# Attention layers: the scalar engine builds the masked queries for both layers, one query semaphore counted per head pair replaces the key semaphore, and a keys-only buffer replaces `qkT`

A Trainium2 kernel in raw Bass, reviewed for correctness before it was run.

## The reference

~~~python
import numpy as np
import jax
import jax.numpy as jnp
def _softmax(x, axis=-1):
    return jax.nn.softmax(x, axis=axis)
def _gelu(x):
    return jax.nn.gelu(x, approximate=True)
def _silu(x):
    return jax.nn.silu(x)
def _sigmoid(x):
    return jax.nn.sigmoid(x)
def _layernorm(x, axis=-1, eps=1e-05):
    m = jnp.mean(x, axis=axis, keepdims=True)
    v = jnp.var(x, axis=axis, keepdims=True)
    return (x - m) / jnp.sqrt(v + eps)
def _scatter_add(tgt, idx, src, axis=0):
    return tgt.at[idx].add(src)
def _segment_sum(src, seg, n):
    return jax.ops.segment_sum(src, seg, n)
kernel_name = 'mk_recurrent_d2_jaxref_r8_484435'
def setup_inputs(seed: int=0):
    np.random.seed(seed)
    _w = jnp.asarray
    def _L0_attn_setup():
        import jax, jax.numpy as jnp
        import numpy as np
        import math
        D_MODEL = 128
        N_HEADS = 16
        D_HEAD = D_MODEL // N_HEADS
        WINDOW = 32
        SCALE = 1.0 / math.sqrt(D_HEAD)
        def _window_mask(seq_len: int) -> jnp.ndarray:
            i = jnp.arange(seq_len)[:, None]
            j = jnp.arange(seq_len)[None, :]
            allowed = (j <= i) & (j > i - WINDOW)
            return jnp.where(allowed, 0.0, -jnp.inf).astype(jnp.float32)
        key = jax.random.key(seed)
        kx, kqkv, kout = jax.random.split(key, 3)
        x = jax.random.normal(kx, (2, 256, D_MODEL), dtype=jnp.float32)
        lim_qkv = math.sqrt(6.0 / (D_MODEL + 3 * D_MODEL))
        W_qkv = jax.random.uniform(kqkv, (D_MODEL, 3 * D_MODEL), dtype=jnp.float32, minval=-lim_qkv, maxval=lim_qkv)
        lim_out = math.sqrt(6.0 / (D_MODEL + D_MODEL))
        W_out = jax.random.uniform(kout, (D_MODEL, D_MODEL), dtype=jnp.float32, minval=-lim_out, maxval=lim_out)
        return {'x': x, 'W_qkv': W_qkv, 'W_out': W_out}
    _L0_attn_in = _L0_attn_setup()
    def _L0_ffn_setup():
        import jax, jax.numpy as jnp
        import numpy as np
        CAPACITY_FACTOR = 1.25
        key = jax.random.key(seed)
        k1, k2, k3, k4 = jax.random.split(key, 4)
        B, T, D, F, E = (4, 512, 128, 512, 8)
        s = 0.02
        return {'x': jax.random.normal(k1, (B, T, D), dtype=jnp.float32), 'wg': jax.random.normal(k2, (D, E), dtype=jnp.float32) * s, 'W1': jax.random.normal(k3, (E, D, F), dtype=jnp.float32) * s, 'b1': jnp.zeros((E, F), dtype=jnp.float32), 'W2': jax.random.normal(k4, (E, F, D), dtype=jnp.float32) * s, 'b2': jnp.zeros((E, D), dtype=jnp.float32)}
    _L0_ffn_in = _L0_ffn_setup()
    def _L1_attn_setup():
        import jax, jax.numpy as jnp
        import numpy as np
        import math
        DIM = 128
        HEADS = 16
        HEAD_DIM = DIM // HEADS
        key = jax.random.key(seed)
        ks = jax.random.split(key, 7)
        b, n = (2, 256)
        scale = 1.0 / math.sqrt(DIM)
        x = jax.random.normal(ks[0], (b, n, DIM), dtype=jnp.float32)
        Wq = jax.random.normal(ks[1], (DIM, DIM), dtype=jnp.float32) * scale
        Wk = jax.random.normal(ks[2], (DIM, DIM), dtype=jnp.float32) * scale
        Wv = jax.random.normal(ks[3], (DIM, DIM), dtype=jnp.float32) * scale
        Wo = jax.random.normal(ks[4], (DIM, DIM), dtype=jnp.float32) * scale
        bo = jnp.zeros((DIM,), dtype=jnp.float32)
        denom_bias = jnp.zeros((1, HEADS, 1, 1), dtype=jnp.float32)
        return {'x': x, 'Wq': Wq, 'Wk': Wk, 'Wv': Wv, 'Wo': Wo, 'bo': bo, 'denom_bias': denom_bias}
    _L1_attn_in = _L1_attn_setup()
    def _L1_ffn_setup():
        import jax, jax.numpy as jnp
        import numpy as np
        B, S, DIM = (4, 512, 128)
        BASE_COUPLING = 0.1
        NUM_CYCLES = 3
        def _gelu(x):
            return jax.nn.gelu(x, approximate=False)
        def _coupling_net(h, w1, b1, w2, b2, w3, b3, w4, b4):
            h = _gelu(h @ w1 + b1)
            h = _gelu(h @ w2 + b2)
            h = _gelu(h @ w3 + b3)
            return jax.nn.sigmoid(h @ w4 + b4)
        def _global_net(h, w1, b1, w2, b2, w3, b3):
            h = _gelu(h @ w1 + b1)
            h = _gelu(h @ w2 + b2)
            return jax.nn.sigmoid(h @ w3 + b3)
        def _twist(x):
            o_r, o_i, p_r, p_i = jnp.split(x, 4, axis=-1)
            return jnp.concatenate([p_r, -p_i, -o_r, o_i], axis=-1)
        key = jax.random.key(seed)
        ks = jax.random.split(key, 9)
        d = DIM
        def w(k, fan_in, fan_out):
            return jax.random.normal(k, (fan_in, fan_out), dtype=jnp.float32) / np.sqrt(fan_in).astype(np.float32)
        inp = {'x': jax.random.normal(ks[0], (B, S, d), dtype=jnp.float32)}
        cn_dims = [(d, d), (d, d // 2), (d // 2, d // 4), (d // 4, 1)]
        for i, (a, b) in enumerate(cn_dims):
            inp[f'cn_w{i + 1}'] = w(ks[1 + i], a, b)
            inp[f'cn_b{i + 1}'] = jnp.zeros((b,), dtype=jnp.float32)
        gc_dims = [(d, d // 2), (d // 2, d // 4), (d // 4, 1)]
        for i, (a, b) in enumerate(gc_dims):
            inp[f'gc_w{i + 1}'] = w(ks[5 + i], a, b)
            inp[f'gc_b{i + 1}'] = jnp.zeros((b,), dtype=jnp.float32)
        inp['adaptive_range'] = jnp.full((1,), 0.2, dtype=jnp.float32)
        return inp
    _L1_ffn_in = _L1_ffn_setup()
    _d = {'L0_attn_x': _L0_attn_in['x'], 'L0_attn_W_qkv': _L0_attn_in['W_qkv'], 'L0_attn_W_out': _L0_attn_in['W_out'], 'L0_ffn_wg': _L0_ffn_in['wg'], 'L0_ffn_W1': _L0_ffn_in['W1'], 'L0_ffn_b1': _L0_ffn_in['b1'], 'L0_ffn_W2': _L0_ffn_in['W2'], 'L0_ffn_b2': _L0_ffn_in['b2'], 'L1_attn_Wq': _L1_attn_in['Wq'], 'L1_attn_Wk': _L1_attn_in['Wk'], 'L1_attn_Wv': _L1_attn_in['Wv'], 'L1_attn_Wo': _L1_attn_in['Wo'], 'L1_attn_bo': _L1_attn_in['bo'], 'L1_attn_denom_bias': _L1_attn_in['denom_bias'], 'L1_ffn_cn_w1': _L1_ffn_in['cn_w1'], 'L1_ffn_cn_b1': _L1_ffn_in['cn_b1'], 'L1_ffn_cn_w2': _L1_ffn_in['cn_w2'], 'L1_ffn_cn_b2': _L1_ffn_in['cn_b2'], 'L1_ffn_cn_w3': _L1_ffn_in['cn_w3'], 'L1_ffn_cn_b3': _L1_ffn_in['cn_b3'], 'L1_ffn_cn_w4': _L1_ffn_in['cn_w4'], 'L1_ffn_cn_b4': _L1_ffn_in['cn_b4'], 'L1_ffn_gc_w1': _L1_ffn_in['gc_w1'], 'L1_ffn_gc_b1': _L1_ffn_in['gc_b1'], 'L1_ffn_gc_w2': _L1_ffn_in['gc_w2'], 'L1_ffn_gc_b2': _L1_ffn_in['gc_b2'], 'L1_ffn_gc_w3': _L1_ffn_in['gc_w3'], 'L1_ffn_gc_b3': _L1_ffn_in['gc_b3'], 'L1_ffn_adaptive_range': _L1_ffn_in['adaptive_range']}
    _x0 = _d['L0_attn_x']
    _d['L0_attn_x'] = jax.random.normal(jax.random.fold_in(jax.random.key(seed), 1), (16, 256, 128), dtype=_x0.dtype)
    del _x0
    return _d
def reference(L0_attn_x, L0_attn_W_qkv, L0_attn_W_out, L0_ffn_wg, L0_ffn_W1, L0_ffn_b1, L0_ffn_W2, L0_ffn_b2, L1_attn_Wq, L1_attn_Wk, L1_attn_Wv, L1_attn_Wo, L1_attn_bo, L1_attn_denom_bias, L1_ffn_cn_w1, L1_ffn_cn_b1, L1_ffn_cn_w2, L1_ffn_cn_b2, L1_ffn_cn_w3, L1_ffn_cn_b3, L1_ffn_cn_w4, L1_ffn_cn_b4, L1_ffn_gc_w1, L1_ffn_gc_b1, L1_ffn_gc_w2, L1_ffn_gc_b2, L1_ffn_gc_w3, L1_ffn_gc_b3, L1_ffn_adaptive_range):
    def _L0_attn_ref(x, W_qkv, W_out):
        import jax, jax.numpy as jnp
        import numpy as np
        import math
        D_MODEL = 128
        N_HEADS = 16
        D_HEAD = D_MODEL // N_HEADS
        WINDOW = 32
        SCALE = 1.0 / math.sqrt(D_HEAD)
        def _window_mask(seq_len: int) -> jnp.ndarray:
            i = jnp.arange(seq_len)[:, None]
            j = jnp.arange(seq_len)[None, :]
            allowed = (j <= i) & (j > i - WINDOW)
            return jnp.where(allowed, 0.0, -jnp.inf).astype(jnp.float32)
        B, S, _ = x.shape
        qkv = x @ W_qkv
        qkv = qkv.reshape(B, S, 3, N_HEADS, D_HEAD)
        qkv = jnp.transpose(qkv, (2, 0, 3, 1, 4))
        q, k, v = (qkv[0], qkv[1], qkv[2])
        scores = jnp.einsum('bhsd,bhtd->bhst', q, k) * SCALE
        scores = scores + _window_mask(S)[None, None]
        weights = jax.nn.softmax(scores, axis=-1)
        out = jnp.einsum('bhst,bhtd->bhsd', weights, v)
        out = jnp.transpose(out, (0, 2, 1, 3)).reshape(B, S, D_MODEL)
        return out @ W_out
    def _L0_ffn_ref(x, wg, W1, b1, W2, b2):
        import jax, jax.numpy as jnp
        import numpy as np
        CAPACITY_FACTOR = 1.25
        B, T, D = x.shape
        E = wg.shape[1]
        N = B * T
        capacity = int(N / E * CAPACITY_FACTOR) + 1
        xf = x.reshape(N, D)
        logits = xf @ wg
        scores = jax.nn.softmax(logits, axis=-1)
        top1 = jnp.argmax(scores, axis=-1)
        combine_w = jnp.take_along_axis(scores, top1[:, None], axis=1)[:, 0]
        oh = jax.nn.one_hot(top1, E, dtype=jnp.int32)
        rank = jnp.take_along_axis(jnp.cumsum(oh, axis=0), top1[:, None], axis=1)[:, 0] - 1
        valid = rank < capacity
        trash = E * capacity
        slot = jnp.where(valid, top1 * capacity + rank, trash)
        buf = jnp.zeros((E * capacity + 1, D), dtype=x.dtype).at[slot].set(xf)
        eb = buf[:E * capacity].reshape(E, capacity, D)
        h = jax.nn.gelu(jnp.einsum('ecd,edf->ecf', eb, W1) + b1[:, None, :], approximate=False)
        y = jnp.einsum('ecf,efd->ecd', h, W2) + b2[:, None, :]
        yf = y.reshape(E * capacity, D)
        gathered = yf[jnp.minimum(slot, E * capacity - 1)]
        out_flat = jnp.where(valid[:, None], gathered, 0.0) * combine_w[:, None]
        return out_flat.reshape(B, T, D)
    def _L1_attn_ref(x, Wq, Wk, Wv, Wo, bo, denom_bias):
        import jax, jax.numpy as jnp
        import numpy as np
        import math
        DIM = 128
        HEADS = 16
        HEAD_DIM = DIM // HEADS
        b, n, d = x.shape
        h, hd = (HEADS, HEAD_DIM)
        def split_heads(t):
            return t.reshape(b, n, h, hd).transpose(0, 2, 1, 3)
        q = split_heads(x @ Wq.T)
        k = split_heads(x @ Wk.T)
        v = split_heads(x @ Wv.T)
        sim = jnp.einsum('bhid,bhjd->bhij', q, k) / math.sqrt(hd)
        causal_mask = jnp.triu(jnp.ones((n, n), dtype=bool), k=1)
        neg = -jnp.finfo(sim.dtype).max
        sim = jnp.where(causal_mask, neg, sim)
        sim_max = jnp.max(sim, axis=-1, keepdims=True)
        exp_sim = jnp.exp(sim - sim_max)
        denom = jnp.sum(exp_sim, axis=-1, keepdims=True) + jnp.exp(denom_bias)
        attn = exp_sim / denom
        out = jnp.einsum('bhij,bhjd->bhid', attn, v)
        out = out.transpose(0, 2, 1, 3).reshape(b, n, d)
        return out @ Wo.T + bo
    def _L1_ffn_ref(x, cn_w1, cn_b1, cn_w2, cn_b2, cn_w3, cn_b3, cn_w4, cn_b4, gc_w1, gc_b1, gc_w2, gc_b2, gc_w3, gc_b3, adaptive_range):
        import jax, jax.numpy as jnp
        import numpy as np
        B, S, DIM = (4, 512, 128)
        BASE_COUPLING = 0.1
        NUM_CYCLES = 3
        def _gelu(x):
            return jax.nn.gelu(x, approximate=False)
        def _coupling_net(h, w1, b1, w2, b2, w3, b3, w4, b4):
            h = _gelu(h @ w1 + b1)
            h = _gelu(h @ w2 + b2)
            h = _gelu(h @ w3 + b3)
            return jax.nn.sigmoid(h @ w4 + b4)
        def _global_net(h, w1, b1, w2, b2, w3, b3):
            h = _gelu(h @ w1 + b1)
            h = _gelu(h @ w2 + b2)
            return jax.nn.sigmoid(h @ w3 + b3)
        def _twist(x):
            o_r, o_i, p_r, p_i = jnp.split(x, 4, axis=-1)
            return jnp.concatenate([p_r, -p_i, -o_r, o_i], axis=-1)
        global_context = x.mean(axis=1, keepdims=True)
        gf = _global_net(global_context, gc_w1, gc_b1, gc_w2, gc_b2, gc_w3, gc_b3)
        out = x
        for _ in range(NUM_CYCLES):
            tf = _coupling_net(out, cn_w1, cn_b1, cn_w2, cn_b2, cn_w3, cn_b3, cn_w4, cn_b4)
            combined = 0.7 * gf + 0.3 * tf
            coupling = BASE_COUPLING + adaptive_range * (combined - 0.5) * 2.0
            out = out + coupling * _twist(out)
        return out
    x = L0_attn_x
    xn = _layernorm(x, axis=-1)
    s = _L0_attn_ref(xn, L0_attn_W_qkv, L0_attn_W_out)
    g = _silu(_L0_ffn_ref(xn, L0_ffn_wg, L0_ffn_W1, L0_ffn_b1, L0_ffn_W2, L0_ffn_b2))
    x = x + s * g
    xn = _layernorm(x, axis=-1)
    s = _L1_attn_ref(xn, L1_attn_Wq, L1_attn_Wk, L1_attn_Wv, L1_attn_Wo, L1_attn_bo, L1_attn_denom_bias)
    g = _silu(_L1_ffn_ref(xn, L1_ffn_cn_w1, L1_ffn_cn_b1, L1_ffn_cn_w2, L1_ffn_cn_b2, L1_ffn_cn_w3, L1_ffn_cn_b3, L1_ffn_cn_w4, L1_ffn_cn_b4, L1_ffn_gc_w1, L1_ffn_gc_b1, L1_ffn_gc_w2, L1_ffn_gc_b2, L1_ffn_gc_w3, L1_ffn_gc_b3, L1_ffn_adaptive_range))
    x = x + s * g
    return x
_drawn_inputs = setup_inputs
def setup_inputs(seed=0):
    import zlib
    import numpy as np
    out = dict(_drawn_inputs(seed))
    spreads = {'L0_ffn_b1': (0.0, 0.8),
     'L0_ffn_b2': (0.0, 0.8),
     'L1_attn_bo': (0.0, 0.8),
     'L1_attn_denom_bias': (0.0, 2.0),
     'L1_ffn_cn_b1': (0.0, 2.0),
     'L1_ffn_cn_b2': (0.0, 2.0),
     'L1_ffn_cn_b3': (0.0, 2.0),
     'L1_ffn_gc_b1': (0.0, 2.0),
     'L1_ffn_gc_b2': (0.0, 2.0)}
    factors = {'L0_attn_W_qkv': 8.0,
     'L0_attn_W_out': 8.0,
     'L0_ffn_wg': 8.0,
     'L0_ffn_W1': 8.0,
     'L0_ffn_W2': 8.0,
     'L1_ffn_cn_w1': 64.0,
     'L1_ffn_cn_w2': 64.0,
     'L1_ffn_cn_w3': 64.0,
     'L1_ffn_cn_w4': 64.0,
     'L1_ffn_gc_w1': 64.0,
     'L1_ffn_gc_w2': 64.0,
     'L1_ffn_gc_w3': 64.0,
     'L1_attn_Wq': 8.0,
     'L1_attn_Wk': 8.0,
     'L1_attn_Wv': 8.0,
     'L1_attn_Wo': 8.0}
    for name, (base, spread) in spreads.items():
        noise = np.random.default_rng([zlib.crc32(name.encode()), seed]).standard_normal(out[name].shape)
        drawn = base * np.exp(spread * noise) if base else spread * noise
        out[name] = jnp.asarray(drawn.astype(out[name].dtype))
    for name, factor in factors.items():
        out[name] = (out[name] * factor).astype(out[name].dtype)
    return out
~~~

## The kernel before

This version passed the check below.

Parts that the change does not touch are left out, as marked.

~~~python
from contextlib import ExitStack
import numpy as np
import concourse.bass as bass
from concourse import mybir
F32 = mybir.dt.float32
BF16 = mybir.dt.bfloat16
U32 = mybir.dt.uint32
ALU = mybir.AluOpType
ACT = mybir.ActivationFunctionType
AX = mybir.AxisListType
P = 128
B, S, D = 16, 256, 128
N = B * S
TILES = N // P
HEADS, HD = 16, 8
HG = 4
WINDOW = 32
QB = 32
JB = S // QB
EXPERTS, FF = 8, 512
FC = FF // P
CAPACITY = int(N / EXPERTS * 1.25) + 1
ET = 6
ER = -(-CAPACITY // ET)
EROWS = ET * ER
TRASH = EXPERTS * EROWS
CT = 4
CHUNKS = TILES // CT
CW = CT * P
CYCLES = 3
EPS = 1e-5
MASKED = -3.0e38
N_SECOND = 26
C2 = EROWS // 2
_AT = {}
_WIDTH = 0
for _name, _w in (("ident", 128), ("tri", 128), ("identrep", 128), ("onesbd", 32),
                  ("mask0", 64), ("qmask", 8), ("iota", 8), ("sign", 1), ("reset", 256)):
    _AT[_name] = (_WIDTH, _WIDTH + _w)
    _WIDTH += _w
def constants():
# ... lines 42 to 44 left out
        c[:, _AT[name][0]:_AT[name][1]] = a
    put("ident", np.eye(P))
    put("tri", p[:, None] <= p[None, :])
    put("identrep", (p[:, None] % 32 == p[None, :] % 32) & (p[:, None] % 64 < 32))
    put("sign", np.where(p[:, None] // 32 % 3 == 0, 1, -1))
    put("onesbd", p[:, None] // 32 == np.arange(32)[None, :] // HD)
    q, k = (p % 32)[:, None], np.arange(32)[None, :]
    put("mask0", np.concatenate([np.where(k > q, 0, MASKED), np.where(k <= q, 0, MASKED)], 1))
    pair, head = np.arange(8)[None, :] // 4, np.arange(8)[None, :] % 4
    put("qmask", ((p[:, None] // HD) % HG == head) * ((p[:, None] // 32) % 2 == pair) / np.sqrt(np.float32(HD)))
    put("iota", np.arange(8)[None, :] - 8.0)
    put("reset", (np.arange(256) % TILES != 0)[None, :])
    return c
class Layer:
    def __init__(self, sem, name, rounds, window):
        self.name, self.window = name, window
        self.units = [(r, pair) for r in rounds for pair in (0, 1)]
        self.U = len(self.units)
        self.x_staged = sem(f"{name}_x_staged")
        self.qk_made = sem(f"{name}_qk_made")
        self.v_made = sem(f"{name}_v_made")
        self.k_ready = sem(f"{name}_k_ready")
        self.q_ready = sem(f"{name}_q_ready")
        self.v_ready_act = sem(f"{name}_v_ready_act")
        self.v_ready_dve = sem(f"{name}_v_ready_dve")
        self.scores_made = sem(f"{name}_scores_made")
        self.max_made = sem(f"{name}_max_made")
        self.shifted = sem(f"{name}_shifted")
        self.probs_made = sem(f"{name}_probs_made")
        self.turned = sem(f"{name}_turned")
        self.pv_made = sem(f"{name}_pv_made")
        self.divided = sem(f"{name}_divided")
        self.o_ready = sem(f"{name}_o_ready")
        self.out_made = sem(f"{name}_out_made")
        self.out_taken = sem(f"{name}_out_taken")
        self.largest_found = sem(f"{name}_largest_found")
        self.fin_ready = sem(f"{name}_fin_ready")
    def keys(self, j):
        return (max(0, 32 * (j - 1)), 64 if j else 32) if self.window else (0, 32 * (j + 1))
    def offsets(self, blocks):
        at, out = 0, []
        for j in blocks:
            out.append((j, at))
# ... lines 88 to 93 left out
def each(eng, begin, end, step):
    step(begin, 0, True, False)
    step(begin + 1, 1, False, False)
    if end - begin > 4:
        with eng.Fori(begin + 2, end - 2, 2) as n:
            step(n, 0, False, False)
            step(n + 1, 1, False, False)
    step(end - 2, 0, False, False)
    step(end - 1, 1, False, True)
class Chain:
    def __init__(self, eng, sem, base=0):
# ... lines 105 to 109 left out
def two_blocks(nc, d, out):
    ds = bass.ds
    with ExitStack() as ctx:
        def sb(name, shape, dt=F32):
            return ctx.enter_context(nc.sbuf_tensor(name, shape, dt))
        def sem(name):
            return ctx.enter_context(nc.semaphore(name))
        xin_rows = nc.dram_tensor("xin_rows", (TRASH, D), F32).ap()
        y_rows = nc.dram_tensor("y_rows", (TRASH + 1, D), F32).ap()
        x_dram = d["L0_attn_x"].rearrange("a (s p) d -> p (a s) d", p=P)
        out_dram = out.rearrange("a (s p) d -> p (a s) d", p=P)
        cf = sb("cf", [P, _WIDTH])
        const = {k: cf[:, a:b] for k, (a, b) in _AT.items()}
        identrep = sb("identrep", [P, P], BF16)
        mask0 = sb("mask0", [P, 64], BF16)
# ... lines 125 to 135 left out
        bo = sb("bo", [P, D])
        ebias = sb("ebias", [P, HG])
        cn_w1 = sb("cn_w1", [P, 128])
        cn_w2 = sb("cn_w2", [P, 64])
# ... lines 140 to 147 left out
        X = sb("X", [P, TILES, D])
        XN = sb("XN", [P, TILES, D])
        XNT = sb("XNT", [P, N])
        BIG = sb("BIG", [P, 2 * HG * JB * S])
        SRES = BIG[:, 0:N].rearrange("p (t d) -> p t d", d=D)
        G = BIG[:, N:2 * N].rearrange("p (t d) -> p t d", d=D)
        PT0 = BIG[:, 2 * N:3 * N].rearrange("p (a g c) -> p a g c", a=2, g=HG)
        PT1 = BIG[:, :].rearrange("p (a g k q) -> p a g k q", a=2, g=HG, k=JB)
        XNS = sb("XNS", [P, 2, CT, D])
        XTS = sb("XTS", [P, 2, CW])
        ST = sb("ST", [P, 2, CT, 6])
        MV = sb("MV", [P, 2, CT, 2])
        VE = sb("VE", [P, 2, CT])
        RS = sb("RS", [P, 2, CT])
        TH = sb("TH", [P, 2, CT, D])
        SG = sb("SG", [P, 2, CT, D])
        LG = sb("LG", [P, TILES, EXPERTS])
        RA, RB = (TH[:, 0, 2 * i:2 * i + 2, :].rearrange("p a (t e) -> p (a t) e", e=EXPERTS) for i in (0, 1))
        OH = SG[:, 0, 0:2, :].rearrange("p a (e t) -> p (a e) t", t=TILES)
        OHB = sb("OHB", [P, EXPERTS, TILES], BF16)
        CN, CS = (SG[:, i, 2:4, :].rearrange("p a c -> p (a c)") for i in (0, 1))
        R1 = sb("R1", [P, TILES])
        R2 = sb("R2", [P, TILES])
        R3 = sb("R3", [P, TILES])
        R4 = sb("R4", [P, TILES])
        PROB = sb("PROB", [P, TILES])
        SLOT = sb("SLOT", [P, TILES], U32)
        xT = sb("xT", [P, 2, S])
        DT = sb("DT", [P, S])
        RC = sb("RC", [P, JB, HG])
        qkT = sb("qkT", [P, 2, 2 * S])
        qx = sb("qx", [P, 2, 2, JB, HG, QB])
        Vbd = sb("Vbd", [P, 2, JB, P])
        MX = sb("MX", [P, 2, 2, JB])
        PR = sb("PR", [P, 2, 2, 480])
        RD = sb("RD", [P, 2, S])
        oT = sb("oT", [P, 2, S])
        OB = sb("OB", [P, 2, 2, D])
        W1s = BIG[:, N:N + 2 * FF].rearrange("p (a f) -> p a f", a=2)
        W2s = BIG[:, N + 2 * FF:N + 4 * FF].rearrange("p (a f d) -> p a f d", a=2, f=FC)
        EB = BIG[0:ER, N + 4 * FF:N + 4 * FF + 2 * ET * D].rearrange("p (a i d) -> p a i d", a=2, i=ET)
        EBT = BIG[:, 3 * N:3 * N + 2 * EROWS].rearrange("p (a c) -> p a c", a=2)
        HT = BIG[:, 3 * N + 2 * EROWS:3 * N + (2 + FC) * EROWS].rearrange("p (f c) -> p f c", f=FC)
        YB = sb("YB", [ER, 2, ET, D])
        U, UT, TC, TM, hA = (BIG[:, 4 * CW * i:4 * CW * (i + 1)].rearrange("p (a c) -> p a c", a=4) for i in range(5))
        hB = BIG[:, 20 * CW:22 * CW].rearrange("p (a c) -> p a c", a=2)
        hC = BIG[0:64, 22 * CW:24 * CW].rearrange("p (a c) -> p a c", a=2)
        CTX = sb("CTX", [P, B])
        g1 = sb("g1", [64, B])
        g2 = sb("g2", [32, B])
        GA = sb("GA", [P, B])
        AB = sb("AB", [P, B])
        sc = sb("sc", [P, 4])
        def spread_values(copy, psV, par, blocks, *func):
            for hh in range(HG):
                for jj in blocks:
                    src = psV[32 * jj:32 * jj + 32, 0:2 * D].rearrange("p (t g h d) -> p t g h d", t=2, g=HG, d=HD)[:, :, :, hh]
                    dst = Vbd[32 * hh:32 * hh + 32, par, :, :].rearrange("p (t j) (g h d) -> p t j g h d", j=4, g=HG, d=HD)
                    last = copy(dst[:, :, jj, :, hh], src, *func)
            return last
        PS = [ctx.enter_context(nc.psum_tensor(f"ps{i}", [P, 2, 512], F32)) for i in range(4)]
# ... lines 209 to 221 left out
        norm = [{s: sem(f"n{i}_{s}") for s in ("weighted", "tanh", "gated", "product", "added", "summed", "stats", "shifted",
                                               "scale", "rows", "turned", "staged", "cols", "kept", "logits",
                                               "logits_kept", "ctx")} for i in (0, 1)]
        route = {s: sem(f"r_{s}") for s in ("vec", "shifted", "exp", "onehot", "counts", "tail", "slots")}
# ... lines 226 to 230 left out
        moe = {s: sem(f"m_{s}") for s in ("turned", "cols", "up", "gelu", "down", "y")}
        L0 = Layer(sem, "a0", [list(range(JB))], True)
        L1 = Layer(sem, "a1", [[7, 2, 0], [6, 4], [5, 3, 1]], False)
        ffn = {s: sem(f"f_{s}") for s in ("state", "h1", "g1", "h2", "g2", "h3", "g3", "h4", "t4", "vec", "last", "t5",
                                          "gate", "c1", "e1", "c2", "e2", "c3", "e3", "ab")}
# ... lines 236 to 238 left out
        HALF = B // 2
        block = ctx.enter_context(nc.Block())
        def alone(eng):
            name = str(eng.engine).split(".")[-1]
            if name not in turn_of:
# ... lines 244 to 248 left out
        def _(sp):
# ... lines 250 to 267 left out
            second = [
# ... lines 269 to 278 left out
                (gc_b[2][:, :], everywhere(d["L1_ffn_gc_b3"])), (arange[:, :], everywhere(d["L1_ffn_adaptive_range"])),
            ] + [(ebias[32 * g:32 * g + 32, :], bias[0:1, HG * g:HG * g + HG].broadcast_to([32, HG])) for g in range(HG)]
            assert len(second) == N_SECOND
            for dst, src in second:
# ... lines 283 to 317 left out
        def _(pool):
# ... lines 319 to 325 left out
            def inverse_root(i, c):
                m, par = norm[i], c % 2
                pool.wait_ge(m["stats"], c + 1)
                pool.tensor_scalar(VE[:, par, :], MV[:, par, :, 1], EPS, None, ALU.add).then_inc(m["shifted"], 1)
                pool.wait_ge(m["shifted"], c + 1)
                after(pool, m["rows"], c - 1)
                pool.tensor_tensor(RS[:, par, :], VE[:, par, :], powc[:, :], ALU.pow).then_inc(m["scale"], 1)
            for c in range(CHUNKS):
                inverse_root(0, c)
# ... lines 335 to 337 left out
            for t in range(TILES):
                pool.indirect_dma_start(xin_rows, bass.IndirectOffsetOnAxis(SLOT[:, t:t + 1], 0), XN[:, t, :], None,
                                        bounds_check=TRASH - 1, oob_is_err=False).then_inc(scattered, 16)
            for par in (0, 1):
                pool.wait_ge(y_stored[par], 16 * (EXPERTS // 2))
            def fetch(c):
                for t in range(CT * c, CT * c + CT):
                    pool.indirect_dma_start(G[:, t, :], None, y_rows, bass.IndirectOffsetOnAxis(SLOT[:, t:t + 1], 0)
                                            ).then_inc(gathered[c], 16)
            for c in range(CHUNKS):
                fetch(c)
            for c in range(CHUNKS):
                m, par = norm[1], c % 2
                pool.wait_ge(m["product"], c + 1)
                pool.tensor_tensor(X[:, CT * c:CT * c + CT, :], X[:, CT * c:CT * c + CT, :], SG[:, par, :, :], ALU.add
                                   ).then_inc(m["added"], 1)
                if c:
                    inverse_root(1, c - 1)
            inverse_root(1, CHUNKS - 1)
            A = L1
            def stage(n, par):
                after(pool, A.v_made, n - 1)
                pool.tensor_copy(xT[:, par, :], XNT[:, ds(n * S, S)]).then_inc(A.x_staged, 1)
            def widen(n, par):
                pool.wait_ge(A.k_ready, n + 1)
                after(pool, A.scores_made, A.U * n - A.U)
                alone(pool)
                for pair in (0, 1):
                    for hh in range(HG):
                        q = pool.tensor_scalar(qx[:, par, pair, :, hh, :],
                                               qkT[:, par, 0:S].rearrange("p (j q) -> p j q", q=QB),
                                               const["qmask"][:, 4 * pair + hh:4 * pair + hh + 1], None, ALU.mult)
                q.then_inc(A.q_ready, 1)
            def finish(n, par):
                pool.wait_ge(A.out_taken, n + 1)
                pool.tensor_tensor(SG[:, par, 0:2, :], TH[:, par, 0:2, :], XN[:, ds(2 * n, 2), :], ALU.mult
                                   ).then_inc(A.shifted, 1)
                pool.wait_ge(A.shifted, n + 1)
                after(pool, stored[par], 16 * (n // 2) if isinstance(n, int) else even(n, par))
                pool.tensor_tensor(OB[:, par, :, :], X[:, ds(2 * n, 2), :], SG[:, par, 0:2, :], ALU.add
                                   ).then_inc(A.fin_ready, 1)
            def attend(n, par, first, last):
                if first:
                    stage(n, par)
                    widen(n, par)
                if not last:
                    stage(n + 1, 1 - par)
                    widen(n + 1, 1 - par)
                if not first:
                    finish(n - 1, 1 - par)
                if last:
                    finish(n, par)
            pool.wait_ge(ffn["gate"], CHUNKS)
            each(pool, 0, B, attend)
        @block.tensor
        def _(pe):
            def turn_rows(i, c):
                m, par = norm[i], c % 2
                pe.wait_ge(m["rows"], c + 1)
                after(pe, m["cols"], c - 1)
                for t in range(CT):
                    last = pe.transpose(PS[0][:, par, P * t:P * t + P], XNS[:, par, t, :], const["ident"])
                last.then_inc(m["turned"], 1)
            def gate_logits(c):
                m, par = norm[0], c % 2
                pe.wait_ge(m["staged"], c + 1)
                after(pe, m["logits_kept"], c - 1)
                for t in range(CT):
                    last = pe.matmul(PS[1][:, par, 8 * t:8 * t + 8], XTS[:, par, P * t:P * t + P], wg[:, :],
                                     start=True, stop=True)
                last.then_inc(m["logits"], 1)
            pe.wait_ge(consts_in, 16)
            for c in range(CHUNKS + 1):
                if c < CHUNKS:
                    turn_rows(0, c)
                if c == 1:
                    pe.wait_ge(gate_in, 16)
                if c > 0:
                    gate_logits(c - 1)
            pe.wait_ge(pool_consts, 2)
            pe.wait_ge(vector_consts, 3)
            pe.wait_ge(route["onehot"], 1)
            ohb = OHB[:, :, :].rearrange("p e t -> p (e t)")
            pe.matmul(PS[2][:, 0, 0:256], tri[:, :], ohb, start=True, stop=True)
            pe.matmul(PS[2][:, 1, 0:256], ones[:, :], ohb, start=True, stop=True).then_inc(route["counts"], 1)
            pe.wait_ge(first_in, 4 * 16)
            pe.wait_ge(route["vec"], 12)
            def attention(A, w_qkv, w_out, begin, end):
                psS = [PS[0], PS[1]]
                psO, psQK, psOut, psV = PS[2][:, 0, :], PS[2][:, 1, :], PS[3][:, 0, :], PS[3][:, 1, :]
                def qkv(n, par):
                    pe.wait_ge(A.x_staged, n + 1)
                    after(pe, A.k_ready, n)
                    if A.window:
                        after(pe, A.q_ready, n)
                    for i in (0, 1):
                        last = pe.matmul(psQK[:, i * S:(i + 1) * S], w_qkv[:, i * D:(i + 1) * D], xT[:, par, :],
                                         start=True, stop=True)
                    last.then_inc(A.qk_made, 1)
                    after(pe, A.v_ready_act, n)
                    after(pe, A.v_ready_dve, n)
                    for t in (0, 1):
                        last = pe.matmul(psV[:, D * t:D * t + D], xT[:, par, P * t:P * t + P], w_qkv[:, 2 * D:3 * D],
                                         start=True, stop=True)
                    last.then_inc(A.v_made, 1)
                def scores(n, par, u):
                    blocks, pair = A.units[u]
                    slot = u % 2
                    if u == 0:
                        pe.wait_ge(A.q_ready, n + 1)
                        pe.wait_ge(A.k_ready, n + 1)
                    after(pe, A.shifted if A.window else A.probs_made, A.U * n + u - 1)
                    for j, at in A.offsets(blocks)[0]:
                        k0, kn = A.keys(j)
                        for i in (0, 1):
                            pe.matmul(psS[slot][:, i, at:at + kn],
                                      qx[64 * i:64 * i + 64, par, pair, j, :, :].rearrange("p h q -> p (h q)"),
                                      qkT[64 * i:64 * i + 64, par, S + k0:S + k0 + kn], start=True, stop=False)
                        for i in (0, 1):
                            mk = mask0[64 * i:64 * i + 64, 64 - kn if A.window else 32:64]
                            last = pe.matmul(psS[slot][:, i, at + kn - mk.shape[1]:at + kn], identrep[64 * i:64 * i + 64, :],
                                             mk, start=False, stop=True)
                    last.then_inc(A.scores_made, 1)
                def values(n, par):
                    pe.wait_ge(A.turned, A.U * (n + 1))
                    pe.wait_ge(A.v_ready_act, n + 1)
                    pe.wait_ge(A.v_ready_dve, n + 1)
                    after(pe, A.o_ready, n)
                    for kb in range(JB):
                        qn = min(S - 32 * kb, 64 if A.window else S)
                        q0 = 32 * kb
                        for part in (0, 1):
                            for g in range(HG):
                                rhs = PT0[:, par, g, 64 * kb:64 * kb + qn] if A.window else PT1[:, par, g, kb, q0:S]
                                w = Vbd[:, par, kb, 32 * g:32 * g + 32] if part == 0 else const["onesbd"]
                                last = pe.matmul(psO[32 * g:32 * g + 32, part * S + q0:part * S + q0 + qn], w, rhs,
                                                 start=(kb == 0 and part == 0), stop=(kb == JB - 1),
                                                 skip_group_check=True, tile_position=(0, 32 * g))
                    last.then_inc(A.pv_made, 1)
                def project(n, par):
                    pe.wait_ge(A.o_ready, n + 1)
                    after(pe, A.out_taken, n)
                    for t in (0, 1):
                        last = pe.matmul(psOut[:, t * D:t * D + D], oT[:, par, t * P:t * P + P], w_out[:, :],
                                         start=True, stop=True)
                    last.then_inc(A.out_made, 1)
                def step(n, par, first, last):
                    if first:
                        qkv(n, par)
                    for u in range(A.U):
                        scores(n, par, u)
                        if u == (2 if A.U > 2 else 0) and not last:
                            qkv(n + 1, 1 - par)
                        if u == 1 and not first:
                            values(n - 1, 1 - par)
                        if u == (4 if A.U > 2 else 1) and not first:
                            project(n - 1, 1 - par)
                    if last:
# ... lines 496 to 499 left out
            def expert(e, par, first, last):
                arrived = 16 * (e // 2 + 1) if isinstance(e, int) else even(e, par) + 16
                pe.wait_ge(rows_in[par], arrived)
                after(pe, moe["cols"], 2 * e)
                for i in range(ET):
                    t = pe.transpose(PS[0][:, i // 3, ER * (i % 3):ER * (i % 3) + ER], EB[:, par, i, :],
                                     const["ident"][0:ER, 0:ER])
                    if i % 3 == 2:
                        t.then_inc(moe["turned"], 1)
                pe.wait_ge(experts_in[par], 2 * arrived)
                for f in range(FC):
                    for h in (0, 1):
# ... lines 512 to 515 left out
                        pe.matmul(PS[1 + (k % 4) // 2][:, k % 2, 0:C2], W1s[:, par, P * f:P * f + P],
                                  EBT[:, par, C2 * h:C2 * h + C2], start=True, stop=True).then_inc(moe["up"], 1)
                for h in (0, 1):
                    pe.wait_ge(moe["gelu"], 8 * e + 8)
# ... lines 520 to 534 left out
            pe.wait_ge(norm[1]["ctx"], CHUNKS)
            pe.matmul(PS[3][0:64, 0, 0:B], gc_w[0][:, :], CTX[:, :], start=True, stop=True).then_inc(f["c1"], 1)
            pe.wait_ge(f["e1"], 1)
            pe.matmul(PS[3][0:32, 0, 64:64 + B], gc_w[1][:, :], g1[:, :], start=True, stop=True).then_inc(f["c2"], 1)
            pe.wait_ge(f["e2"], 1)
            pe.matmul(PS[3][:, 0, 128:128 + B], gc_w3r[:, :], g2[:, :], start=True, stop=True).then_inc(f["c3"], 1)
            pe.wait_ge(f["ab"], 1)
            pe.wait_ge(norm[1]["cols"], CHUNKS)
            for i in range(2):
                for cyc in range(CYCLES):
                    k = CYCLES * i + cyc
                    for q in range(4):
                        pe.wait_ge(f["state"], 16 * i + 4 * cyc + q + 1)
                        pe.matmul(PS[2 * (q // 2)][:, q % 2, :], cn_w1[:, :], U[:, q, :], start=True, stop=True
                                  ).then_inc(f["h1"], 1)
                    if i and cyc == 0:
                        pe.wait_ge(f["gate"], 4)
                    for p in (0, 1):
                        pe.wait_ge(f["g1"], 4 * k + 2 * p + 2)
                        for s in (0, 1):
                            last = pe.matmul(PS[2 * p + 1][64 * s:64 * s + 64, 0, :], cn_w2[:, :], hA[:, 2 * p + s, :],
                                             start=True, stop=True, tile_position=(0, 64 * s))
                        last.then_inc(f["h2"], 1)
                    for p in (0, 1):
                        pe.wait_ge(f["g2"], 2 * k + p + 1)
                        pe.matmul(PS[2 * p + 1][0:64, 1, :], cn_w3[:, :], hB[:, p, :], start=True, stop=True
                                  ).then_inc(f["h3"], 1)
                    for p in (0, 1):
                        pe.wait_ge(f["g3"], 2 * k + p + 1)
                        for s in (0, 1):
                            pe.matmul(PS[2 * p][:, s, :], cn_w4r[:, s, :], hC[:, p, :], start=True, stop=True
                                      ).then_inc(f["h4"], 1)
                for q in range(4):
                    pe.wait_ge(f["state"], 16 * i + 13 + q)
                    for t in range(CT):
                        last = pe.transpose(PS[2 * (q // 2) + 1][:, q % 2, P * t:P * t + P], U[:, q, P * t:P * t + P],
                                            const["ident"])
                    last.then_inc(f["last"], 1)
            pe.wait_ge(ffn["gate"], CHUNKS)
            attention(L1, w_qkv1, w_out1, 0, B)
        @block.scalar
        def _(act):
            def keep_columns(i, c):
                m, par = norm[i], c % 2
                act.wait_ge(m["turned"], c + 1)
                if i == 0:
                    after(act, m["logits"], c - 1)
                    act.activation(XTS[:, par, :], PS[0][:, par, :], ACT.Copy).then_inc(m["staged"], 1)
                act.activation(XNT[:, CW * c:CW * c + CW], PS[0][:, par, :], ACT.Copy).then_inc(m["cols"], 1)
                if i == 0:
                    act.activation(XN[:, CT * c:CT * c + CT, :], XNS[:, par, :, :], ACT.Copy).then_inc(m["kept"], 1)
            for c in range(CHUNKS):
                keep_columns(0, c)
            act.wait_ge(norm[0]["cols"], CHUNKS)
            act.wait_ge(route["shifted"], 1)
            act.activation(RB[:, :, :], RA[:, :, :], ACT.Exp).then_inc(route["exp"], 1)
            def attention(A, begin, end):
                psS = [PS[0], PS[1]]
                psQK, psOut, psV = PS[2][:, 1, :], PS[3][:, 0, :], PS[3][:, 1, :]
                def stage(n, par):
                    if not A.window:
                        return
                    after(act, A.v_made, n - 1)
                    alone(act)
                    act.activation(xT[:, par, :], XNT[:, ds(n * S, S)], ACT.Copy).then_inc(A.x_staged, 1)
                def split(n, par):
                    act.wait_ge(A.qk_made, n + 1)
                    after(act, A.scores_made, A.U * n - A.U)
                    if A.window:
                        for pair in (0, 1):
                            for hh in range(HG):
                                q = act.activation(qx[:, par, pair, :, hh, :], psQK[:, 0:S].rearrange("p (j q) -> p j q", q=QB),
                                                   ACT.Copy, scale=const["qmask"][:, 4 * pair + hh:4 * pair + hh + 1])
                        q.then_inc(A.q_ready, 1)
                        act.activation(qkT[:, par, S:2 * S], psQK[:, S:2 * S], ACT.Copy).then_inc(A.k_ready, 1)
                    else:
                        act.activation(qkT[:, par, :], psQK[:, :], ACT.Copy).then_inc(A.k_ready, 1)
                def probs(n, par, u):
                    blocks, pair = A.units[u]
                    slot = u % 2
                    cols, width = A.offsets(blocks)
                    if A.window:
                        act.wait_ge(A.shifted, A.U * n + u + 1)
                        act.activation(PR[:, slot, :, 0:width], PR[:, slot, :, 0:width], ACT.Exp).then_inc(A.probs_made, 1)
                        return
                    after(act, A.turned, A.U * n + u - 1)
                    act.wait_ge(A.max_made, A.U * n + u + 1)
                    for j, at in cols:
                        kn = A.keys(j)[1]
                        for g in (0, 1):
                            last = act.activation(PR[:, slot, g, at:at + kn], psS[slot][:, g, at:at + kn], ACT.Exp,
                                                  bias=MX[:, slot, g, j:j + 1])
                    last.then_inc(A.probs_made, 1)
                def spread(n, par):
                    act.wait_ge(A.v_made, n + 1)
                    after(act, A.pv_made, n - 1)
                    spread_values(act.activation, psV, par, (0, 1), ACT.Copy).then_inc(A.v_ready_act, 1)
                def keep(n, par):
                    if not A.window:
                        return
                    act.wait_ge(A.out_made, n + 1)
                    alone(act)
                    act.activation(SRES[:, ds(2 * n, 2), :].rearrange("p t d -> p (t d)"), psOut[:, 0:S], ACT.Copy
                                   ).then_inc(A.out_taken, 1)
                def step(n, par, first, last):
# ... lines 640 to 645 left out
                    for u in range(A.U):
                        probs(n, par, u)
                        if u == (3 if A.U > 2 else 0) and not last:
                            split(n + 1, 1 - par)
                    if not last:
# ... lines 651 to 658 left out
            def expert(e, par, first, last):
                for f in range(FC):
                    for h in (0, 1):
                        k = 2 * f + h
                        act.wait_ge(moe["up"], 8 * e + k + 1)
                        if k == 0:
                            after(act, moe["down"], 2 * e)
                        alone(act)
                        act.activation(HT[:, f, C2 * h:C2 * h + C2], PS[1 + (k % 4) // 2][:, k % 2, 0:C2], ACT.Gelu,
                                       bias=b1[:, ds(FC * e + f, 1)]).then_inc(moe["gelu"], 1)
# ... lines 669 to 682 left out
            act.wait_ge(f["c1"], 1)
            act.activation(g1[:, :], PS[3][0:64, 0, 0:B], ACT.Gelu, bias=gc_b[0][:, :], scale=1.0 / S).then_inc(f["e1"], 1)
            act.wait_ge(f["c2"], 1)
            act.activation(g2[:, :], PS[3][0:32, 0, 64:64 + B], ACT.Gelu, bias=gc_b[1][:, :]).then_inc(f["e2"], 1)
            act.wait_ge(f["c3"], 1)
            act.wait_ge(net_consts, 1)
            act.activation(GA[:, :], PS[3][:, 0, 128:128 + B], ACT.Tanh, bias=sc[:, 2:3], scale=0.5).then_inc(f["e3"], 1)
            for i in range(2):
                for cyc in range(CYCLES):
# ... lines 692 to 703 left out
                    for q in range(4):
                        act.wait_ge(f["h4"], 4 * k + q + 1)
                        act.activation(TC[:, q, :], PS[2 * (q // 2)][:, q % 2, :], ACT.Tanh, bias=sc[:, 3:4], scale=0.5
                                       ).then_inc(f["t4"], 1)
                for q in range(4):
                    act.wait_ge(f["last"], 4 * i + q + 1)
                    z = PS[2 * (q // 2) + 1][:, q % 2, :]
                    act.activation(TC[:, q, :], z, ACT.Tanh, scale=0.5)
                    act.activation(TM[:, q, :], z, ACT.Copy, scale=0.5).then_inc(f["t5"], 1)
            attention(L1, 0, B)
        @block.vector
        def _(dve):
# ... lines 716 to 724 left out
            def normalise(i, c):
                m, par = norm[i], c % 2
                dve.wait_ge(m["scale"], c + 1)
                after(dve, m["turned"], c - 1)
                if i == 0:
# ... lines 730 to 734 left out
            for c in range(CHUNKS + 2):
# ... lines 736 to 739 left out
                if c == 1:
                    dve.wait_ge(consts_in, 16)
                    dve.tensor_copy(identrep[:, :], const["identrep"]).then_inc(vector_consts, 1)
                    dve.tensor_copy(mask0[:, :], const["mask0"]).then_inc(vector_consts, 1)
                    dve.tensor_copy(tri[:, :], const["tri"]).then_inc(vector_consts, 1)
                if 0 < c <= CHUNKS:
                    normalise(0, c - 1)
# ... lines 747 to 785 left out
            def attention(A, begin, end):
# ... lines 787 to 792 left out
                def largest(n, par, u):
                    blocks, pair = A.units[u]
                    slot = u % 2
                    cols, width = A.offsets(blocks)
                    dve.wait_ge(A.scores_made, A.U * n + u + 1)
                    if A.window:
                        dve.tensor_reduce(MX[:, slot, :, 0:1], psS[slot][:, :, 0:32], AX.X, ALU.max)
# ... lines 800 to 831 left out
                def divide(n, par):
# ... lines 833 to 843 left out
                    after(dve, A.out_made, n - 1)
                    dve.tensor_tensor(oT[:, par, :], psO[:, 0:S], RD[:, par, :], ALU.mult).then_inc(A.o_ready, 1)
                def take(n, par):
                    if A.window:
# ... lines 848 to 891 left out
            dve.tensor_scalar(sc[:, 2:3], gc_b[2][:, :], 0.5, None, ALU.mult)
            dve.tensor_scalar(sc[:, 3:4], cn_b[3][:, :], 0.5, None, ALU.mult).then_inc(net_consts, 1)
            dve.wait_ge(L0.out_taken, B)
            m = norm[1]
# ... lines 896 to 924 left out
            ab = Chain(dve, f["ab"])
            dve.tensor_scalar(AB[:, :], GA[:, :], 0.7, None, ALU.mult).then_inc(f["vec"], 1)
            dve.wait_ge(f["vec"], 1)
            dve.tensor_scalar(AB[:, :], AB[:, :], arange[:, 0:1], 0.1, ALU.mult, ALU.add).then_inc(f["vec"], 1)
            dve.wait_ge(f["vec"], 2)
            dve.tensor_scalar(AB[:, :], AB[:, :], const["sign"], None, ALU.mult).then_inc(f["ab"], 1)
            dve.wait_ge(f["ab"], 1)
            dve.wait_ge(norm[1]["cols"], CHUNKS)
            for i in range(2):
# ... lines 934 to 937 left out
                for cyc in range(CYCLES):
                    k = CYCLES * i + cyc
                    for q in range(4):
# ... lines 941 to 948 left out
                        dve.wait_ge(swapped[q], 32 * (k + 1))
                        dve.tensor_tensor(TM[:, q, :], UT[:, q, :], TC[:, q, :], ALU.mult).then_inc(f["vec"], 1)
                        dve.wait_ge(f["vec"], v + 2)
                        dve.tensor_tensor(U[:, q, :], U[:, q, :], TM[:, q, :], ALU.add).then_inc(f["state"], 1)
                for q in range(4):
                    dve.wait_ge(f["t5"], 4 * i + q + 1)
                    t0 = CT * (4 * i + q)
                    dve.scalar_tensor_tensor(XN[:, t0:t0 + CT, :].rearrange("p t d -> p (t d)"), TC[:, q, :], 1.0, TM[:, q, :],
                                             ALU.add, ALU.mult).then_inc(f["gate"], 1)
            dve.wait_ge(bias_made, 1)
            attention(L1, 0, B)
_NATURAL = ["L0_attn_x", "L0_attn_W_qkv", "L0_attn_W_out", "L0_ffn_wg", "L0_ffn_b2", "L1_attn_bo", "L1_attn_denom_bias",
# ... lines 961 to 974 left out
def kernel(**inputs):
# ... lines 976 to 979 left out
    d = {k: nc.dram_tensor(f"in_{k}_dram", a.shape, mybir.dt.from_np(a.dtype), kind="ExternalInput").ap()
         for k, a in arrays.items()}
    out = nc.dram_tensor("out_dram", (B, S, D), F32, kind="ExternalOutput").ap()
# ... lines 983 to 986 left out
~~~

## The change

The second layer's query widening moves from the Pool engine to the scalar engine, so both layers read the projected queries straight from PSUM and the round trip through `qkT` goes away. Only the keys then need copying, which halves that buffer to `kT`. `q_ready` now counts twice per sequence, once per head pair, so the tensor engine can start the first pair's scores while the second pair's queries are still being written, and `k_ready` is dropped.

~~~diff
--- before.py
+++ after.py
@@ -62,9 +62,8 @@
         self.U = len(self.units)
         self.x_staged = sem(f"{name}_x_staged")
         self.qk_made = sem(f"{name}_qk_made")
         self.v_made = sem(f"{name}_v_made")
-        self.k_ready = sem(f"{name}_k_ready")
         self.q_ready = sem(f"{name}_q_ready")
         self.v_ready_act = sem(f"{name}_v_ready_act")
         self.v_ready_dve = sem(f"{name}_v_ready_dve")
         self.scores_made = sem(f"{name}_scores_made")
@@ -174,9 +173,9 @@
         SLOT = sb("SLOT", [P, TILES], U32)
         xT = sb("xT", [P, 2, S])
         DT = sb("DT", [P, S])
         RC = sb("RC", [P, JB, HG])
-        qkT = sb("qkT", [P, 2, 2 * S])
+        kT = sb("kT", [P, 2, S])
         qx = sb("qx", [P, 2, 2, JB, HG, QB])
         Vbd = sb("Vbd", [P, 2, JB, P])
         MX = sb("MX", [P, 2, 2, JB])
         PR = sb("PR", [P, 2, 2, 480])
@@ -357,18 +356,8 @@
             A = L1
             def stage(n, par):
                 after(pool, A.v_made, n - 1)
                 pool.tensor_copy(xT[:, par, :], XNT[:, ds(n * S, S)]).then_inc(A.x_staged, 1)
-            def widen(n, par):
-                pool.wait_ge(A.k_ready, n + 1)
-                after(pool, A.scores_made, A.U * n - A.U)
-                alone(pool)
-                for pair in (0, 1):
-                    for hh in range(HG):
-                        q = pool.tensor_scalar(qx[:, par, pair, :, hh, :],
-                                               qkT[:, par, 0:S].rearrange("p (j q) -> p j q", q=QB),
-                                               const["qmask"][:, 4 * pair + hh:4 * pair + hh + 1], None, ALU.mult)
-                q.then_inc(A.q_ready, 1)
             def finish(n, par):
                 pool.wait_ge(A.out_taken, n + 1)
                 pool.tensor_tensor(SG[:, par, 0:2, :], TH[:, par, 0:2, :], XN[:, ds(2 * n, 2), :], ALU.mult
                                    ).then_inc(A.shifted, 1)
@@ -378,12 +367,10 @@
                                    ).then_inc(A.fin_ready, 1)
             def attend(n, par, first, last):
                 if first:
                     stage(n, par)
-                    widen(n, par)
                 if not last:
                     stage(n + 1, 1 - par)
-                    widen(n + 1, 1 - par)
                 if not first:
                     finish(n - 1, 1 - par)
                 if last:
                     finish(n, par)
@@ -426,11 +413,9 @@
                 psS = [PS[0], PS[1]]
                 psO, psQK, psOut, psV = PS[2][:, 0, :], PS[2][:, 1, :], PS[3][:, 0, :], PS[3][:, 1, :]
                 def qkv(n, par):
                     pe.wait_ge(A.x_staged, n + 1)
-                    after(pe, A.k_ready, n)
-                    if A.window:
-                        after(pe, A.q_ready, n)
+                    after(pe, A.q_ready, 2 * n)
                     for i in (0, 1):
                         last = pe.matmul(psQK[:, i * S:(i + 1) * S], w_qkv[:, i * D:(i + 1) * D], xT[:, par, :],
                                          start=True, stop=True)
                     last.then_inc(A.qk_made, 1)
@@ -442,18 +427,17 @@
                     last.then_inc(A.v_made, 1)
                 def scores(n, par, u):
                     blocks, pair = A.units[u]
                     slot = u % 2
-                    if u == 0:
-                        pe.wait_ge(A.q_ready, n + 1)
-                        pe.wait_ge(A.k_ready, n + 1)
+                    if u < 2:
+                        pe.wait_ge(A.q_ready, 2 * n + u + 1)
                     after(pe, A.shifted if A.window else A.probs_made, A.U * n + u - 1)
                     for j, at in A.offsets(blocks)[0]:
                         k0, kn = A.keys(j)
                         for i in (0, 1):
                             pe.matmul(psS[slot][:, i, at:at + kn],
                                       qx[64 * i:64 * i + 64, par, pair, j, :, :].rearrange("p h q -> p (h q)"),
-                                      qkT[64 * i:64 * i + 64, par, S + k0:S + k0 + kn], start=True, stop=False)
+                                      kT[64 * i:64 * i + 64, par, k0:k0 + kn], start=True, stop=False)
                         for i in (0, 1):
                             mk = mask0[64 * i:64 * i + 64, 64 - kn if A.window else 32:64]
                             last = pe.matmul(psS[slot][:, i, at + kn - mk.shape[1]:at + kn], identrep[64 * i:64 * i + 64, :],
                                              mk, start=False, stop=True)
@@ -599,17 +583,15 @@
                     act.activation(xT[:, par, :], XNT[:, ds(n * S, S)], ACT.Copy).then_inc(A.x_staged, 1)
                 def split(n, par):
                     act.wait_ge(A.qk_made, n + 1)
                     after(act, A.scores_made, A.U * n - A.U)
-                    if A.window:
-                        for pair in (0, 1):
-                            for hh in range(HG):
-                                q = act.activation(qx[:, par, pair, :, hh, :], psQK[:, 0:S].rearrange("p (j q) -> p j q", q=QB),
-                                                   ACT.Copy, scale=const["qmask"][:, 4 * pair + hh:4 * pair + hh + 1])
+                    for pair in (0, 1):
+                        for hh in range(HG):
+                            q = act.activation(qx[:, par, pair, :, hh, :], psQK[:, 0:S].rearrange("p (j q) -> p j q", q=QB),
+                                               ACT.Copy, scale=const["qmask"][:, 4 * pair + hh:4 * pair + hh + 1])
+                        if pair == 0:
+                            act.activation(kT[:, par, :], psQK[:, S:2 * S], ACT.Copy)
                         q.then_inc(A.q_ready, 1)
-                        act.activation(qkT[:, par, S:2 * S], psQK[:, S:2 * S], ACT.Copy).then_inc(A.k_ready, 1)
-                    else:
-                        act.activation(qkT[:, par, :], psQK[:, :], ACT.Copy).then_inc(A.k_ready, 1)
                 def probs(n, par, u):
                     blocks, pair = A.units[u]
                     slot = u % 2
                     cols, width = A.offsets(blocks)
~~~

## The check

The check is the build for the chip, then a run in the instruction-level simulator with its race detector on. The run must end, and the outputs must be finite and agree with the reference within bounds. The ways it can end:

A. it passes
B. a data race: two accesses to the same memory (SBUF, PSUM or DRAM) that nothing orders, a PSUM bank conflict among them
C. a semaphore race: a wait that different increments can meet, or an increment or clear that is not ordered with a wait and can change what the wait sees
D. deadlock or hang: instructions wait on each other for ever, whether the build finds the cycle, the simulator stops, or the run times out
E. NaN or inf turns up in an output or on the way
F. wrong values: finite, but they differ from the reference by more than the check allows
G. a read of memory that was never written or still holds another tile's data, or an access out of bounds
H. the build refuses the kernel: no space, an operand or instruction that the hardware rules do not allow, or a check of the builder such as low-precision accumulation
I. the chip stops the program with an error

## The review, before the run

The riskiest part is the hand-over of `qx` and `kT` from ACT to PE, because two semaphores were merged into one.

**`kT`, written by ACT and read by PE.**
- `split` issues four `qx` copies for pair 0, each assigned to `q`. It then issues `act.activation(kT[:, par, :], psQK[:, S:2 * S], ACT.Copy)`, whose result is discarded, and then `q.then_inc(A.q_ready, 1)`.
- `q` is still the fourth `qx` activation, so the increment fires when that one completes. The key copy comes after it in ACT's queue and carries no increment of its own.
- `scores` with u = 0 waits `pe.wait_ge(A.q_ready, 2 * n + u + 1)`, that is 2n+1, then reads `kT[64 * i:64 * i + 64, par, k0:k0 + kn]`.
- The value 2n+1 says pair 0's queries have landed. It says nothing about the key copy, which ACT has only just started.
- The old code waited for `k_ready`, attached to the key copy itself.

Other possible orderings for that read:
- **L0, n = 0.** `after(pe, A.shifted ..., -1)` is presumably no wait. PE's other waits (`x_staged`, `qk_made`'s source) precede the split. Nothing orders the read after the copy, and `kT` has never been written.
- **L0, n ≥ 1.** The extra wait is `shifted` ≥ 2n-1, which is unit 0 of sequence n-1. ACT runs `split(n)` only after `probs(n-1, 0)`, so that wait does not cover the copy either. The race repeats every trip.
- **L1, n ≥ 1.** The wait is `probs_made` ≥ 6n-1, which is `probs(n-1, 4)`. ACT issues it after `split(n)` at u = 3, so these trips are covered. L1 at n = 0 is exposed as L0 is.
- **u = 1** waits 2n+2, carried by pair 1's last `qx` copy. That copy follows the key copy in ACT's FIFO, so it is safe, as are all later units.

The copy moves 256 columns. By the Trainium skill's VectorE page (errata cycle table), a ScalarE PSUM read costs a fixed term of about 172 cycles plus the columns, so the exposed window is several hundred cycles.

**`psQK` reuse.** `after(pe, A.q_ready, 2 * n)` waits for pair 1 of sequence n-1, which follows every ACT read of the bank, the key copy included. Safe.

**`qx` and `kT` reuse.** `after(act, A.scores_made, A.U * n - A.U)` means all units of n-2 are scored before the same parity is rewritten. Safe.

**Counts.** Each split adds 2, and the waits are 2n+1, 2n+2 and 2n. Units alternate pair 0 and pair 1, so u = 0 and u = 1 match their increments. One engine increments `q_ready`, in order.

**Deadlock.** In L1, PE issues `qkv(n+1)` after u = 2 and ACT splits after `probs` u = 3. Splits still depend only on `qk_made` and older scores, so there is no cycle. Pool no longer takes part in the query path.

**Pool.** `stage` still waits on `v_made` before rewriting `xT`. `finish` keeps its `shifted` and `stored` waits.

**PSUM banks.** `psQK` is `PS[2][:, 1, :]` and `psO` is `PS[2][:, 0, :]`. Each is 512 fp32, so they are separate banks.

**Shapes and numerics.** `kT` holds S columns per parity and the index drops the S offset consistently. The L1 scale by `qmask` is the same multiplication on another engine. SBUF use falls.

The place that deserves the least trust is `q.then_inc(A.q_ready, 1)` after the key copy for pair 0. The detector should report the unordered ACT write and PE read of `kT` in the first L0 sequence. A NaN from the unwritten buffer is the less likely first symptom.

A 3%, B 87%, C 1%, D 1%, E 3%, F 1%, G 3%, H 1%, I 0%.

Forecast: B

## The result

The version failed with a data race.

~~~text
RaceCondition: Single-core race (core 0)
READ(kT) without proper synchronization with prior op WRITE(kT) which is Activation instruction #31, but this READ is only synchronized with Activation instructions through #30.
Prior Instruction I-4260 : ACT Activation out=[dt.float32@kT_set:[[512, 128], [1, 256]]] in=[dt.float32@ps2_set+768:[[1024, 128], [1, 256]], 0, 1, 0] func=ActivationFunctionType.Copy 
Current Instruction I-791 :  PE Matmult wait:S[a0_q_ready]>=1 out=[dt.float32@ps0_set:[[1024, 128], [1, 32]]] in=[dt.float32@kT_set:[[512, 64], [1, 32]], dt.float32@qx_set:[[4096, 64], [1, 128]]] start_tensor_calc=True stop_tensor_calc=False tile_size=(64, 128) tile_position=(0, 0) 
~~~

## The repair

A later version passed the same check. Against the failing version:

~~~diff
--- before.py
+++ after.py
@@ -578,24 +578,23 @@
                 def stage(n, par):
                     if not A.window:
                         return
                     after(act, A.v_made, n - 1)
                     alone(act)
                     act.activation(xT[:, par, :], XNT[:, ds(n * S, S)], ACT.Copy).then_inc(A.x_staged, 1)
                 def split(n, par):
                     act.wait_ge(A.qk_made, n + 1)
                     after(act, A.scores_made, A.U * n - A.U)
+                    act.activation(kT[:, par, :], psQK[:, S:2 * S], ACT.Copy)
                     for pair in (0, 1):
                         for hh in range(HG):
                             q = act.activation(qx[:, par, pair, :, hh, :], psQK[:, 0:S].rearrange("p (j q) -> p j q", q=QB),
                                                ACT.Copy, scale=const["qmask"][:, 4 * pair + hh:4 * pair + hh + 1])
-                        if pair == 0:
-                            act.activation(kT[:, par, :], psQK[:, S:2 * S], ACT.Copy)
                         q.then_inc(A.q_ready, 1)
                 def probs(n, par, u):
                     blocks, pair = A.units[u]
                     slot = u % 2
                     cols, width = A.offsets(blocks)
                     if A.window:
                         act.wait_ge(A.shifted, A.U * n + u + 1)
                         act.activation(PR[:, slot, :, 0:width], PR[:, slot, :, 0:width], ACT.Exp).then_inc(A.probs_made, 1)
                         return
~~~

## Which parts matter

Each of these was run through the same check:

- only the part of the repair at lines 587 to 587 (from `for pair in (0, 1):`) of the failing version: failed with a data race ("RaceCondition: Single-core race (core 0) / WRITE(kT) without proper synchronization with prior op WRITE(kT) which is Activation instruction #27, but this WRITE is only synchronized with Activation instructions through #26. / Prior Instruction I-4256 : ACT Activation wait:S[a0_qk_made]>=1 out=[dt.float32@kT_set:[[512, 128], [1, 256]]] in=[dt.float32@ps2_set+768:[[1024, 128], [1, 256]], 0, 1, 0] func=ActivationFunctionType.Copy ")
- only the part of the repair at lines 591 to 592 (from `if pair == 0:`) of the failing version: read memory that it had not written, or went out of bounds ("RuntimeError: Attempt to read data for sbuf tensor kT (id: 62) accessed memory that's uninitialized")

## Why

**The fault.** In `split`, the increment for pair 0 sits on the wrong instruction. Four `qx` activations are assigned to `q`. Then `act.activation(kT[:, par, :], psQK[:, S:2 * S], ACT.Copy)` is issued and its result dropped, and `q.then_inc(A.q_ready, 1)` follows. The increment looks as if it comes after the key copy, but it is attached to the fourth `qx` copy, which precedes the key copy in ACT's stream. The old code had `k_ready` on the key copy itself, and `scores` waited for it. The change removed that semaphore.

**How the message arises.** The failing matmul waits `S[a0_q_ready]>=1`. In `pe.wait_ge(A.q_ready, 2 * n + u + 1)` the value 1 means n = 0, u = 0 in layer L0. The 32 key columns, offset 0 in `kT_set` and `tile_position=(0, 0)` fit block 0 with i = 0.

Value 1 is posted by the fourth `qx` copy of pair 0. The tool names the key copy as Activation instruction #31 and says the read is synchronised only through #30. That makes #30 the fourth `qx` copy. The partial run that placed a key copy at the top of `split` agrees: there the first instruction after the `qk_made` wait is #27, so without it #27 to #30 are the four `qx` copies and #31 is the key copy. PE may read `kT` while ACT is still writing it, or before it starts.

From u = 1 on, the wait is 2n+2, posted by pair 1's last copy. That copy follows the key copy, so those reads are ordered.

**The repair.** It moves the single key copy in front of the `for pair` loop. Pair 0's increment then rides on an instruction that follows the key copy, so value 2n+1 covers both the queries and the keys. This cures the ordering and does not merely silence the check. PE waits for an ACT completion that comes after the key copy, and ACT's queue is strict FIFO, as the Trainium skill's PSUM page says.

**Both parts are needed.**
- Adding the early copy and keeping the one in the loop fails with a WRITE–WRITE race on `kT`. The prior write is #27, the early copy, and the later write is ordered only through #26. The tool's line for the later write is not printed. It is most likely the loop's copy in the same `split`. If so, the checker does not take ACT's program order as an ordering of these two writes to `kT`.
- Removing only the loop's copy leaves `kT` with no writer, and the run stops with "accessed memory that's uninitialized".

The rest of the change is not at fault, since the repaired version keeps it and passes: the removal of `widen`, the two `q_ready` counts per sequence, `after(pe, A.q_ready, 2 * n)`, and the smaller `kT`.

Attaching the increment to the key copy, by writing `q = act.activation(kT...)` under `if pair == 0:`, should also order the read (not run).

**Not settled.** The message shown names one race. Whether later L0 trips and L1's first trip race as well follows from reading the waits, not from a run. So does the claim that L1's later trips are covered by `probs_made`.

## On a chip

It could do harm on a chip: the engines run in parallel and synchronise only through semaphores (the Trainium skill, "Trainium Architecture — The Big Picture"), so PE may multiply by old or half-written keys and give wrong scores with no error. By the code, the increment fires before a 256-column copy has finished; no chip run is shown, so how often PE would win is not known.

## The review in hindsight

The review was right. The deciding step was to ask which instruction object `q` names when `q.then_inc(A.q_ready, 1)` runs: "`q` is still the fourth `qx` activation, so the increment fires when that one completes." It then matched the value 2n+1 against the first read of `kT`, checked that no other wait covers L0's first sequence, and named that sequence as the place of the report. The tool's message agrees on all of these.

One small flaw: for a read of the unwritten buffer it named only a NaN, as the less likely first symptom, and gave E and G 3% each. The partial run with no key copy shows that the simulator refuses such a read with a RuntimeError about uninitialised memory, so letter G was the closer alternative. The statement that "the race repeats every trip" in L0 is reasoning from the waits and no run shows it.

## What to carry to other kernels

When two semaphores are merged into one, list every buffer the old waits protected and check that the instruction carrying the new increment is ordered after the last access (write or read) that the old waits covered in each. With `q = ...; other(); q.then_inc(...)`, the increment belongs to `q`, wherever the line stands. Move a write rather than duplicating it: here, with a second write of the same buffer on the same engine and no wait between the two, the race detector reported an unordered WRITE after WRITE.
